# Patch embedding, attention and capacity-limited mixture of experts over image pairs

A Trainium2 kernel in raw Bass, and a series of changes to it. Each change is traced through the code, then its result is given.

The kernel handles two images at a time: a patch convolution with neighbour shifts, three normalisations, eight-head attention, a top-6 router over 64 experts with a capacity limit, and the expert sum. Each of the five engine queues runs its own program, and the queues meet only through counting semaphores. The experts of one pair run as 33 units, 32 with two routed experts each and one shared, and, except in the last pair, every unit step also carries one step of the next pair's attention on the same queues. PSUM holds a bank each for gate, up, share and y, plus the four-bank tensor `A`, which convolution, attention and router use in turn. Some semaphores start with credits so that the first unit or pair passes its waits.

## The inputs

The reference program's inputs, by name, type and shape:

~~~text
x: float32 [64, 3, 224, 224]
cls_tok: float32 [1, 1, 128]
L0_tok_W_main: float32 [64, 768]
L0_tok_b_main: float32 [64]
L0_tok_W_sx: float32 [16, 768]
L0_tok_b_sx: float32 [16]
L0_tok_W_sy: float32 [16, 768]
L0_tok_b_sy: float32 [16]
L0_tok_ln_g: float32 [128]
L0_tok_ln_b: float32 [128]
L0_attn_w_qkv: float32 [384, 128]
L0_attn_w_proj: float32 [128, 128]
L0_attn_b_proj: float32 [128]
L0_ffn_router_w: float32 [64, 128]
L0_ffn_bias: float32 [64]
L0_ffn_shared_w_gate: float32 [2, 64, 128]
L0_ffn_shared_w_up: float32 [2, 64, 128]
L0_ffn_shared_w_down: float32 [2, 128, 64]
L0_ffn_w_gate: float32 [64, 64, 128]
L0_ffn_w_up: float32 [64, 64, 128]
L0_ffn_w_down: float32 [64, 128, 64]
~~~

## The kernel

This version passes the check below.

~~~python
from contextlib import ExitStack
import concourse.bass as bass
from concourse import mybir
F32 = mybir.dt.float32
F32R = mybir.dt.float32r
BF16 = mybir.dt.bfloat16
ALU = mybir.AluOpType
ACT = mybir.ActivationFunctionType
AX_X = mybir.AxisListType.X
D = 128
HEADS, HD = 8, 16
PS, HP = 16, 8
GRID = 14
NTOK = 1 + GRID * GRID
PAIR = 2 * NTOK
COLS = PAIR + 2
T = 99
START = [0, T, NTOK, NTOK + T]
WIDTH = [T, NTOK - T, T, NTOK - T]
EXPERTS, TOPK, F = 64, 6, 64
ROUTED = EXPERTS // 2
UNITS = ROUTED + 1
EPS = 1e-5
GATE_EPS = 1e-9
LOWEST = -104.0
FILLER = -1e30
CHOSEN = 1.0
CREDITS_Y = 2
ROUTE_STEPS = 13
CONV_AT = {1: 2, 2: 2, 3: 2, 4: 2}
BY_POOL = [24, 25, 26, 27, 28, 29, 30, 31]
def vit_layer(nc, x, conv_w, conv_b, masks, perm, ident, cls_tok, ln_g, ln_b, w_qk, w_v, w_p, b_proj,
              w_r, b_r, w_gate, w_up, w_down, select, before, out):
    B = x.shape[0]
    PAIRS = B // 2
    CAPACITY = float(max(1, int(B * NTOK * TOPK * 2.0 / EXPERTS)))
    with ExitStack() as ctx:
        def sb(name, shape, dt=F32):
            return ctx.enter_context(nc.sbuf_tensor(name, shape, dt))
        def sem(name):
            return ctx.enter_context(nc.semaphore(name))
        def sems(name, n):
            return [sem(f"{name}{i}") for i in range(n)]
        gate_ps = ctx.enter_context(nc.psum_tensor("gate_ps", [128, 512], F32))
        up_ps = ctx.enter_context(nc.psum_tensor("up_ps", [128, 512], F32))
        share_ps = ctx.enter_context(nc.psum_tensor("share_ps", [128, 512], F32))
        y_ps = ctx.enter_context(nc.psum_tensor("y_ps", [128, 512], F32))
        A = ctx.enter_context(nc.psum_tensor("A", [128, 4, 512], F32))
        SCORES = A[0:T, 0:2, 0:PAIR].rearrange("p a (h k) -> p a h k", h=2)
        conv_sb = sb("conv_sb", [96, HP, 128])
        conv_bias = sb("conv_bias", [128, 1])
        mask_sb = sb("mask_sb", [128, 2])
        perm_sb = sb("perm_sb", [128, 128])
        id_sb = sb("id_sb", [128, 128])
        cls_sb = sb("cls_sb", [1, 128])
        lng_sb = sb("lng_sb", [T, 128])
        lnb_sb = sb("lnb_sb", [T, 128])
        bproj_sb = sb("bproj_sb", [T, 128])
        brout_sb = sb("brout_sb", [T, EXPERTS])
        wqk_sb = sb("wqk_sb", [128, 4, 128])
        wv_sb = sb("wv_sb", [128, 128])
        wp_sb = sb("wp_sb", [128, 2, 128])
        wr_sb = sb("wr_sb", [128, EXPERTS])
        before_sb = sb("before_sb", [T, 2, T], BF16)
        half_neg = sb("half_neg", [T, 4])
        gate_hi = sb("gate_hi", [128, UNITS, 128], F32R)
        gate_lo = sb("gate_lo", [128, UNITS, 128], F32R)
        up_hi = sb("up_hi", [128, UNITS, 128], F32R)
        up_lo = sb("up_lo", [128, UNITS, 128], F32R)
        down_sb = sb("down_sb", [128, UNITS, 128])
        stage = down_sb[:].rearrange("p u m -> p (u m)")
        select_sb = sb("select_sb", [128, 8, 128], F32R)
        image = sb("image", [96, 2 * GRID, GRID * PS])
        raw = sb("raw", [128, COLS])
        pad_y = sb("pad_y", [128, 2, 16, 16])
        pad_x = sb("pad_x", [128, 2, 16, 16])
        bn = sb("bn", [T, 3, 4, 6])
        mv = sb("mv", [T, 3, 4, 2])
        var_eps = sb("var_eps", [T, 3, 4])
        rstd = sb("rstd", [T, 3, 4])
        h0 = sb("h0", [T, 4, 128])
        xn = sb("xn", [T, 4, 128])
        xT1 = sb("xT1", [128, COLS])
        q_sb = sb("q_sb", [128, 2, COLS])
        k_sb = sb("k_sb", [128, 2, 4, PAIR])
        v_sb = sb("v_sb", [T, 4, HEADS, 32])
        negmax = sb("negmax", [T, 8, 4])
        sums = sb("sums", [T, 4, HEADS])
        rinv = sb("rinv", [T, 4, HEADS])
        out_sb = sb("out_sb", [T, 4, 128])
        rwide = [xn, out_sb]
        prob = sb("prob", [T, 4, NTOK + 1])
        probT = sb("probT", [T, 2, 2, 4, T])
        heads = sb("heads", [128, 2, COLS])
        h1 = sb("h1", [T, 4, 128])
        before_f = h1[:].rearrange("p j d -> p (j d)")[:, 0:2 * T].rearrange("p (a b) -> p a b", a=2)
        resid = sb("resid", [T, 4, 128])
        xT2 = sb("xT2", [128, COLS])
        logit = sb("logit", [T, 4, EXPERTS])
        lmax = sb("lmax", [T, 4])
        shifted = sb("shifted", [T, 4, EXPERTS + 2])
        marked = sb("marked", [T, 4, EXPERTS + 2])
        top8 = sb("top8", [T, 4, 8])
        topr = sb("topr", [T, 4, 8])
        chosen = sb("chosen", [T, 4, EXPERTS], BF16)
        expl = sb("expl", [T, 4, EXPERTS])
        expc = expl
        zsum = sb("zsum", [T, 3, 4])
        rden = sb("rden", [T, 4])
        slot = logit
        kept = marked[:, :, 0:EXPERTS]
        counts = sb("counts", [T, EXPERTS])
        share_tok = sb("share_tok", [T, 4, 128], F32R)
        share_sb = sb("share_sb", [128, PAIR], F32R)
        x_hi = sb("x_hi", [128, PAIR], F32R)
        x_lo = sb("x_lo", [128, PAIR], F32R)
        tanh = sb("tanh", [128, 2, PAIR])
        hidden = sb("hidden", [128, 3, PAIR])
        y_sb = heads[:, 0, :]
        consts_in = sem("consts_in")
        weights_in = sem("weights_in")
        stage_in = sem("stage_in")
        split_step = sem("split_step")
        presets = sem("presets")
        image_in = sem("image_in")
        conv_done = sem("conv_done")
        conv_read = sem("conv_read")
        raw_step = sem("raw_step")
        raw_ready = sem("raw_ready")
        raw_t = sem("raw_t")
        bn_done = sems("bn_done", 3)
        var_ready = sems("var_ready", 3)
        eps_added = sems("eps_added", 3)
        rstd_ready = sems("rstd_ready", 3)
        z_ready = sem("z_ready")
        scaled = sem("scaled")
        shifted_h0 = sem("shifted_h0")
        h0_ready = sem("h0_ready")
        h0_biased = sem("h0_biased")
        xn1_ready = sem("xn1_ready")
        xn1_t = sem("xn1_t")
        xT1_ready = sem("xT1_ready")
        qk_done = sems("qk_done", 4)
        qk_ready = sems("qk_ready", 4)
        v_done = sem("v_done")
        v_ready = sem("v_ready")
        scores_done = sems("scores_done", 8)
        max_ready = sems("max_ready", 8)
        exp_done = sems("exp_done", 8)
        pt_done = [sems("pt_done_a", 8), sems("pt_done_b", 8)]
        pt_ready = [sems("pt_ready_a", 8), sems("pt_ready_b", 8)]
        pv_done = sems("pv_done", 8)
        pv_read = sems("pv_read", 8)
        rinv_done = sem("rinv_done")
        rwide_ready = sem("rwide_ready")
        rwide_t = sem("rwide_t")
        heads_ready = sem("heads_ready")
        proj_done = sem("proj_done")
        h1_ready = sem("h1_ready")
        xn2_ready = sem("xn2_ready")
        xn2_t = sem("xn2_t")
        xT2_ready = sem("xT2_ready")
        logits_done = sem("logits_done")
        route_step = sem("route_step")
        shifted_ready = sem("shifted_ready")
        chosen_ready = sem("chosen_ready")
        expl_ready = sem("expl_ready")
        rden_ready = sem("rden_ready")
        rank_done = sem("rank_done")
        share_hi = sem("share_hi")
        share_tok_ready = sem("share_tok_ready")
        share_t = sem("share_t")
        share_sb_ready = sem("share_sb_ready")
        x_hi_ready = sem("x_hi_ready")
        x_lo_ready = sem("x_lo_ready")
        resid_copied = sem("resid_copied")
        gate_done = sem("gate_done")
        up_done = sem("up_done")
        share_done = sem("share_done")
        tanh_done = sem("tanh_done")
        share_copied = sem("share_copied")
        silu_done = sem("silu_done")
        gated_done = sem("gated_done")
        hidden_done = sem("hidden_done")
        y_done = sem("y_done")
        y_read = sem("y_read")
        y_t = sem("y_t")
        out_added = sem("out_added")
        out_stored = sem("out_stored")
        out_free = sem("out_free")
        NCONST = 17
        x_view = x.rearrange("(p b) c (t y) x -> p c y b t x", b=2, y=PS)
        out_view = out.rearrange("(p b) t d -> p t b d", b=2)
        IMAGE = 12 * 16
        STORED = 2 * 16
        def combo(c):
            return c // 4, c // 2 % 2, c % 2
        def hold(eng, sem_, value):
            eng.wait_ge(sem_, value)
            eng.nop(nofuse=True)
        block = ctx.enter_context(nc.Block())
        @block.sync
        def _(sp):
            for dst, src in ((conv_sb[:], conv_w.rearrange("p (a b) -> p a b", a=HP)),
                             (conv_bias[:], conv_b), (mask_sb[:], masks), (perm_sb[:], perm),
                             (id_sb[:], ident), (cls_sb[:], cls_tok),
                             (wqk_sb[:], w_qk.rearrange("p (a b) -> p a b", a=4)), (wv_sb[:], w_v),
                             (wp_sb[:], w_p.rearrange("p (a b) -> p a b", a=2)), (wr_sb[:], w_r),
                             (before_f, before.rearrange("p (a b) -> p a b", a=2))):
                sp.dma_start(dst, src).then_inc(consts_in, 16)
            def load_image(p):
                for g in range(2):
                    w = GRID * PS - HP * g
                    for c in range(3):
                        for b in range(2):
                            sp.dma_start(image[48 * g + 16 * c:48 * g + 16 * c + 16, GRID * b:GRID * (b + 1), 0:w],
                                         x_view[p, c, :, b, :, HP * g:HP * g + w]).then_inc(image_in, 16)
            load_image(0)
            for dst, src in ((lng_sb, ln_g), (lnb_sb, ln_b), (bproj_sb, b_proj), (brout_sb, b_r)):
                sp.dma_start(dst[:], src).then_inc(consts_in, 16)
            sp.dma_start(stage, w_gate).then_inc(stage_in, 16)
            sp.wait_ge(split_step, 2)
            sp.dma_start(stage, w_up).then_inc(stage_in, 16)
            sp.wait_ge(split_step, 4)
            sp.dma_start(stage[:, 0:8 * 128], select).then_inc(stage_in, 16)
            sp.wait_ge(split_step, 5)
            sp.dma_start(stage, w_down).then_inc(weights_in, 16)
            for p in (1, 2):
                sp.wait_ge(conv_done, p)
                load_image(p)
            def store(p):
                sp.wait_ge(out_added, p + 1 + CREDITS_Y)
                for half in range(2):
                    w = WIDTH[half]
                    sp.dma_start(out_view[p, T * half:T * half + w],
                                 out_sb[0:w].rearrange("t (b h) d -> t h b d", h=2)[:, half]
                                 ).then_inc(out_stored, 16)
                sp.wait_ge(out_stored, STORED * (p + 1))
                sp.sem_inc(out_free, 1)
            with sp.Fori(0, PAIRS - 3) as p:
                sp.wait_ge(conv_done, p + 3)
                load_image(p + 3)
                store(p)
            for p in range(PAIRS - 3, PAIRS):
                store(p)
        @block.tensor
        def _(pe):
            mm, tr = nc.tensor.matmul, nc.tensor.transpose
            ident_t = id_sb[0:T, 0:T]
            def conv(lo, hi):
                for px in range(lo, hi):
                    last = mm(A[:, 0, 0:2 * GRID * GRID].rearrange("p (t x) -> p t x", x=GRID),
                              conv_sb[:, px, :],
                              image[:].rearrange("p t (x q) -> p t x q", q=PS)[:, :, :, px],
                              start=(px == 0), stop=(px == HP - 1))
                return last
            def tokens_to_features(dst, src):
                for j in range(4):
                    w = WIDTH[j]
                    last = tr(dst[:, START[j]:START[j] + w], src[0:w, j, :], id_sb[0:w, 0:w])
                return last
            def scores(c):
                b, g, half = combo(c)
                j = 2 * b + half
                for r in range(4):
                    last = mm(SCORES[:, r // 2, r % 2], q_sb[:, g, START[j]:START[j] + T],
                              k_sb[:, g, r, NTOK * b:NTOK * (b + 1)], start=True, stop=True)
                last.then_inc(scores_done[c], 1)
            def transpose_probs(c, kt):
                for r in range(4):
                    last = tr(A[0:T, 2, T * r:T * (r + 1)], prob[:, r, T * kt:T * kt + T], ident_t)
                last.then_inc(pt_done[kt][c], 1)
            def weigh_values(c):
                b, g, half = combo(c)
                for r in range(4):
                    for kt in range(2):
                        w = WIDTH[kt]
                        last = mm(A[32 * r:32 * r + 32, 3, 0:T],
                                  v_sb[0:w, 2 * b + kt, 4 * g + r, :], probT[0:w, c % 2, kt, r, :],
                                  start=(kt == 0), stop=(kt == 1), tile_position=(0, 32 * r))
                last.then_inc(pv_done[c], 1)
            def conv_part(u, pixels):
                if u in CONV_AT:
                    lo = sum(n for at, n in CONV_AT.items() if at < u)
                    if lo == 0:
                        pe.wait_ge(image_in, pixels)
                    last = conv(lo, lo + CONV_AT[u])
                    if lo + CONV_AT[u] == HP:
                        last.then_inc(conv_done, 1)
            def attention(u, v, v_conv=None):
                if u == 1:
                    pe.wait_ge(raw_ready, v)
                    for j in range(4):
                        last = tr(A[0:T, 1, 128 * j:128 * j + 128], raw[:, START[j]:START[j] + T], perm_sb[:])
                    last.then_inc(raw_t, 1)
                if u == 6:
                    pe.wait_ge(xn1_ready, v)
                    pe.wait_ge(out_added, v)
                    tokens_to_features(A[:, 2, :], xn).then_inc(xn1_t, 1)
                if u in (7, 8):
                    if u == 7:
                        pe.wait_ge(xT1_ready, v)
                        if v_conv is not None:
                            pe.wait_ge(conv_read, v_conv)
                    for n in (2 * (u - 7), 2 * (u - 7) + 1):
                        mm(A[:, (3 + n) % 4, 0:PAIR], wqk_sb[:, n, :], xT1[:, 0:PAIR],
                           start=True, stop=True).then_inc(qk_done[n], 1)
                if u == 9:
                    pe.wait_ge(qk_ready[0], v)
                    for j in range(4):
                        last = mm(A[0:T, 3, 128 * j:128 * j + 128], xT1[:, START[j]:START[j] + T], wv_sb[:],
                                  start=True, stop=True)
                    last.then_inc(v_done, 1)
                if 12 <= u < 20:
                    c = u - 12
                    pe.wait_ge(pt_ready[1][c], v)
                    if c:
                        pe.wait_ge(pv_read[c - 1], v)
                    weigh_values(c)
                if 11 <= u < 19:
                    c = u - 11
                    pe.wait_ge(exp_done[c], v)
                    transpose_probs(c, 0)
                if 10 <= u < 18:
                    if u == 10:
                        for n in range(4):
                            pe.wait_ge(qk_ready[n], v)
                        pe.wait_ge(v_ready, v)
                    scores(u - 10)
                if 11 <= u < 19:
                    c = u - 11
                    pe.wait_ge(pt_ready[0][c], v)
                    transpose_probs(c, 1)
                if u == 20:
                    pe.wait_ge(rwide_ready, v)
                    for g in range(2):
                        last = tokens_to_features(A[:, g, :], rwide[g])
                    last.then_inc(rwide_t, 1)
                if u == 21:
                    pe.wait_ge(heads_ready, v)
                    for j in range(4):
                        for g in range(2):
                            last = mm(A[0:T, 2, 128 * j:128 * j + 128], heads[:, g, START[j]:START[j] + T],
                                      wp_sb[:, g, :], start=(g == 0), stop=(g == 1))
                    last.then_inc(proj_done, 1)
                if u == 24:
                    pe.wait_ge(xn2_ready, v)
                    tokens_to_features(A[:, 1, :], xn).then_inc(xn2_t, 1)
                if u == 25:
                    pe.wait_ge(xT2_ready, v)
                    for j in range(4):
                        last = mm(A[0:T, 3, EXPERTS * j:EXPERTS * (j + 1)], xT2[:, START[j]:START[j] + T], wr_sb[:],
                                  start=True, stop=True)
                    last.then_inc(logits_done, 1)
                if u == 28:
                    pe.wait_ge(chosen_ready, v)
                    for j in range(5):
                        for i in range(min(j, 3) + 1):
                            kind = 0 if i == j else 1
                            last = mm(A[0:T, 2, EXPERTS * j:EXPERTS * (j + 1)], before_sb[0:WIDTH[i], kind, :],
                                      chosen[0:WIDTH[i], i, :], start=(i == 0), stop=(i == min(j, 3)))
                    last.then_inc(rank_done, 1)
                if u == UNITS:
                    pe.wait_ge(share_tok_ready, v)
                    tokens_to_features(A[:, 3, :], share_tok[:].bitcast(F32)).then_inc(share_t, 1)
            def expert_in(i, n1, v):
                if i == 0:
                    pe.wait_ge(x_lo_ready, v)
                pe.wait_ge(silu_done, n1)
                for w, xs, s, e in ((gate_hi, x_lo, True, False), (gate_lo, x_hi, False, False),
                                    (gate_hi, x_hi, False, True)):
                    last = mm(gate_ps[:, 0:PAIR], w[:, i, :], xs[:], start=s, stop=e)
                last.then_inc(gate_done, 1)
                pe.wait_ge(gated_done, n1)
                for w, xs, s, e in ((up_hi, x_lo, True, False), (up_lo, x_hi, False, False),
                                    (up_hi, x_hi, False, True)):
                    last = mm(up_ps[:, 0:PAIR], w[:, i, :], xs[:], start=s, stop=e)
                last.then_inc(up_done, 1)
            def spread_share(i, n1, v):
                if i == 0:
                    pe.wait_ge(share_sb_ready, v)
                pe.wait_ge(hidden_done, n1)
                if i < ROUTED:
                    at = 32 * (i // 8)
                    mm(share_ps[:, 0:PAIR], select_sb[at:at + 32, i % 8, :], share_sb[at:at + 32, :],
                       start=True, stop=True, tile_position=(at, 0)).then_inc(share_done, 1)
                else:
                    pe.nop().then_inc(share_done, 1)
            def expert_out(i):
                last = mm(y_ps[:, 0:PAIR], down_sb[:, i, :], hidden[:, i % 3, :],
                          start=(i == 0), stop=(i == UNITS - 1))
                if i == UNITS - 1:
                    last.then_inc(y_done, 1)
            def experts_and_attention(v, base, v_next, v_conv, pixels):
                for i in range(UNITS):
                    expert_in(i, base + (i + 1), v)
                    if i >= 2:
                        expert_out(i - 2)
                    spread_share(i, base + (i + 1), v)
                    if v_next is not None:
                        attention(i, v_next, v_conv)
                    if pixels is not None:
                        conv_part(i, pixels)
                expert_out(UNITS - 2)
                if v_next is not None:
                    attention(UNITS, v_next)
                pe.wait_ge(hidden_done, base + (UNITS + 1))
                expert_out(UNITS - 1)
                pe.wait_ge(y_read, v)
                for j in range(4):
                    last = tr(A[0:T, 2, 128 * j:128 * j + 128], y_sb[:, START[j]:START[j] + T], id_sb[:])
                last.then_inc(y_t, 1)
            pe.wait_ge(consts_in, 16 * 15)
            pe.wait_ge(presets, 5)
            pe.wait_ge(image_in, IMAGE)
            conv(0, HP).then_inc(conv_done, 1)
            for u in range(UNITS):
                attention(u, 1, 2)
                conv_part(u, 2 * IMAGE)
            attention(UNITS, 1)
            pe.wait_ge(weights_in, 16)
            pe.wait_ge(split_step, 5)
            with pe.Fori(0, PAIRS - 2) as p:
                experts_and_attention(pe.snap(p + 1), pe.snap(p * UNITS), pe.snap(p + 2), pe.snap(p + 3),
                                      IMAGE * (p + 3))
            experts_and_attention(PAIRS - 1, (PAIRS - 2) * UNITS, PAIRS, None, None)
            experts_and_attention(PAIRS, (PAIRS - 1) * UNITS, None, None, None)
        @block.scalar
        def _(act):
            go = nc.scalar.activation
            def patches(part, v):
                bank = A[:, 0, 0:2 * GRID * GRID]
                if part == 0:
                    act.wait_ge(conv_done, v)
                if part < 2:
                    pad = (pad_y, pad_x)[part]
                    for to, of in ((64, 96), (96, 64)):
                        go(pad[to:to + 32, :, 1:1 + GRID, 1:1 + GRID],
                           bank[of:of + 32].rearrange("p (b t x) -> p b t x", b=2, x=GRID), ACT.Copy,
                           scale=mask_sb[of:of + 32, part:part + 1])
                else:
                    go(raw[:, 0:PAIR].rearrange("p (b n) -> p b n", b=2)[:, :, 1:NTOK],
                       bank.rearrange("p (b n) -> p b n", b=2), ACT.Identity, bias=conv_bias[:, 0:1]
                       ).then_inc(conv_read, 1)
            def attention(u, v, v_conv):
                if u == 6:
                    act.wait_ge(xn1_t, v)
                    go(xT1[:, 0:PAIR], A[:, 2, 0:PAIR], ACT.Copy).then_inc(xT1_ready, 1)
                if u in (7, 8):
                    n = 2 * (u - 7) + 1
                    act.wait_ge(qk_done[n], v)
                    for r in range(4):
                        last = go(k_sb[32 * r:32 * r + 32, n // 2, r, :],
                                  A[32 * r:32 * r + 32, (3 + n) % 4, 0:PAIR], ACT.Copy)
                    last.then_inc(qk_ready[n], 1)
                if u == 9:
                    act.wait_ge(v_done, v)
                    go(v_sb[:, :, :, 0:HD], A[0:T, 3, :].rearrange("p (j h d) -> p j h d", j=4, h=HEADS), ACT.Copy
                       ).then_inc(v_ready, 1)
                if 11 <= u < 19:
                    c = u - 11
                    b, g, half = combo(c)
                    act.wait_ge(max_ready[c], v)
                    if c:
                        act.wait_ge(pt_done[1][c - 1], v)
                    for r in range(4):
                        last = go(prob[:, r, 0:NTOK], SCORES[:, r // 2, r % 2], ACT.Exp,
                                  bias=negmax[:, c, r:r + 1],
                                  accum_out=sums[:, 2 * b + half, 4 * g + r:4 * g + r + 1])
                    last.then_inc(exp_done[c], 1)
                    act.wait_ge(pt_done[0][c], v)
                    go(probT[:, c % 2, 0], A[0:T, 2, 0:4 * T].rearrange("p (r q) -> p r q", r=4), ACT.Copy
                       ).then_inc(pt_ready[0][c], 1)
                if u == 24:
                    act.wait_ge(xn2_t, v)
                    go(xT2[:, 0:PAIR], A[:, 1, 0:PAIR], ACT.Copy).then_inc(xT2_ready, 1)
                if u == 26:
                    act.wait_ge(shifted_ready, v)
                    go(expl[:], shifted[:, :, 0:EXPERTS], ACT.Exp).then_inc(expl_ready, 1)
                if u == 5 and v_conv is not None:
                    for part in range(3):
                        patches(part, v_conv)
            def expert(i, n2):
                act.wait_ge(gate_done, n2)
                go(tanh[:, i % 2, :], gate_ps[:, 0:PAIR], ACT.Tanh, scale=0.5).then_inc(tanh_done, 1)
                if i in BY_POOL:
                    act.wait_ge(silu_done, n2)
                    act.wait_ge(share_done, n2)
                    go(tanh[:, i % 2, :], share_ps[:, 0:PAIR], ACT.Copy).then_inc(share_copied, 1)
            def hand_over(v, units):
                act.wait_ge(up_done, units)
                act.wait_ge(xT2_ready, v)
                go(x_hi[:], xT2[:, 0:PAIR], ACT.Copy).then_inc(x_hi_ready, 1)
            def take_shares(v):
                act.wait_ge(share_t, v)
                go(share_sb[:], A[:, 3, 0:PAIR], ACT.Copy).then_inc(share_sb_ready, 1)
            def read_y(v):
                act.wait_ge(y_done, v)
                go(y_sb[:, 0:PAIR], y_ps[:, 0:PAIR], ACT.Copy).then_inc(y_read, 1)
            act.wait_ge(consts_in, 16 * 15)
            act.wait_ge(presets, 5)
            act.sem_inc(tanh_done, 1)
            for part in range(3):
                patches(part, 1)
            for u in range(UNITS):
                attention(u, 1, 2)
            hand_over(1, 1)
            take_shares(1)
            def experts_and_attention(base, v, v_next, v_conv):
                for i in range(UNITS):
                    expert(i, base + (i + 2))
                    attention(i, v_next, v_conv)
                hand_over(v_next, base + (UNITS + 1))
                take_shares(v_next)
                read_y(v)
            with act.Fori(0, PAIRS - 2) as p:
                experts_and_attention(act.snap(p * UNITS), act.snap(p + 1), act.snap(p + 2), act.snap(p + 3))
            experts_and_attention((PAIRS - 2) * UNITS, PAIRS - 1, PAIRS, None)
            for i in range(UNITS):
                expert(i, (PAIRS - 1) * UNITS + i + 2)
            read_y(PAIRS)
        @block.vector
        def _(dve):
            V = nc.vector
            def statistics(k, src, v):
                for j in range(4):
                    last = V.bn_stats(bn[:, k, j, :], src[:, j, :])
                last.then_inc(bn_done[k], 1)
                hold(dve, bn_done[k], v)
                for j in range(4):
                    last = V.bn_aggr(mv[:, k, j, :], bn[:, k, j, :])
                last.then_inc(var_ready[k], 1)
            def normalise(k, dst, src, v):
                dve.wait_ge(rstd_ready[k], v)
                for j in range(4):
                    last = V.tensor_scalar(dst[:, j, :], src[:, j, :], mv[:, k, j, 0:1], rstd[:, k, j:j + 1],
                                           ALU.subtract, ALU.mult)
                return last
            def attention(u, v, route):
                tok = A[0:T, 1, :].rearrange("p (j d) -> p j d", j=4)
                if u == 1:
                    dve.wait_ge(raw_t, v)
                    statistics(0, tok, v)
                if u == 2:
                    normalise(0, xn, tok, v).then_inc(z_ready, 1)
                if u == 4:
                    dve.wait_ge(h0_ready, v)
                    statistics(1, h0, v)
                if u == 5:
                    normalise(1, xn, h0, v).then_inc(xn1_ready, 1)
                if u in (7, 8):
                    n = 2 * (u - 7)
                    dve.wait_ge(qk_done[n], v)
                    V.tensor_scalar(q_sb[:, n // 2, 0:PAIR], A[:, (3 + n) % 4, 0:PAIR], HD ** -0.5, None, ALU.mult
                                    ).then_inc(qk_ready[n], 1)
                if 12 <= u < 20:
                    c = u - 12
                    b, g, half = combo(c)
                    j = 2 * b + half
                    dve.wait_ge(pv_done[c], v)
                    V.tensor_copy(heads[:, g, START[j]:START[j] + WIDTH[j]], A[:, 3, 0:WIDTH[j]]
                                  ).then_inc(pv_read[c], 1)
                if 10 <= u < 18:
                    c = u - 10
                    dve.wait_ge(scores_done[c], v)
                    V.tensor_reduce(negmax[:, c, :].rearrange("p (a h) -> p a h", a=2), SCORES, AX_X, ALU.max,
                                    negate=True).then_inc(max_ready[c], 1)
                if 11 <= u < 19:
                    c = u - 11
                    dve.wait_ge(pt_done[1][c], v)
                    V.tensor_copy(probT[:, c % 2, 1], A[0:T, 2, 0:4 * T].rearrange("p (r q) -> p r q", r=4)
                                  ).then_inc(pt_ready[1][c], 1)
                if u == 18:
                    dve.wait_ge(exp_done[7], v)
                    V.reciprocal(rinv[:], sums[:]).then_inc(rinv_done, 1)
                if u == 19:
                    dve.wait_ge(rinv_done, v)
                    dve.wait_ge(out_free, v)
                    for g in range(2):
                        for j in range(4):
                            last = V.tensor_copy(rwide[g][:, j, :].rearrange("p (r d) -> p r d", r=4),
                                                 rinv[:, j, 4 * g:4 * g + 4].unsqueeze(2).to_broadcast([T, 4, 32]))
                    last.then_inc(rwide_ready, 1)
                if u == 20:
                    dve.wait_ge(rwide_t, v)
                    dve.wait_ge(pv_read[7], v)
                    for g in range(2):
                        last = V.tensor_tensor(heads[:, g, 0:PAIR], heads[:, g, 0:PAIR], A[:, g, 0:PAIR], ALU.mult)
                    last.then_inc(heads_ready, 1)
                if u == 21:
                    dve.wait_ge(proj_done, v)
                    dve.wait_ge(h0_biased, v)
                    dve.wait_ge(resid_copied, v)
                    V.tensor_tensor(h1[:].rearrange("p j d -> p (j d)"), A[0:T, 2, :],
                                    h0[:].rearrange("p j d -> p (j d)"), ALU.add).then_inc(h1_ready, 1)
                if u == 22:
                    dve.wait_ge(h1_ready, v)
                    statistics(2, h1, v)
                if u == 23:
                    normalise(2, xn, h1, v).then_inc(xn2_ready, 1)
                if u == 25:
                    dve.wait_ge(logits_done, v)
                    V.tensor_tensor(logit[:], A[0:T, 3, 0:4 * EXPERTS].rearrange("p (j e) -> p j e", j=4),
                                    brout_sb[:].unsqueeze(1).to_broadcast([T, 4, EXPERTS]),
                                    ALU.add).then_inc(route_step, 1)
                    dve.wait_ge(route_step, route + 1)
                    V.tensor_reduce(lmax[:], logit[:], AX_X, ALU.max).then_inc(route_step, 1)
                    dve.wait_ge(route_step, route + 2)
                    V.tensor_tensor(logit[:], logit[:], lmax[:].unsqueeze(2).to_broadcast([T, 4, EXPERTS]),
                                    ALU.subtract).then_inc(route_step, 1)
                    dve.wait_ge(route_step, route + 3)
                    V.tensor_scalar(shifted[:, :, 0:EXPERTS], logit[:], LOWEST, None, ALU.max
                                    ).then_inc(shifted_ready, 1)
                if u == 26:
                    hold(dve, shifted_ready, v)
                    for j in range(4):
                        last = V.max(top8[:, j, :], shifted[:, j, 0:EXPERTS])
                    last.then_inc(route_step, 1)
                    dve.wait_ge(route_step, route + 4)
                    V.tensor_copy(topr[:, :, 0:TOPK], top8[:, :, 0:TOPK]).then_inc(route_step, 1)
                    hold(dve, route_step, route + 5)
                    for j in range(4):
                        last = V.match_replace(marked[:, j, :], topr[:, j, :], shifted[:, j, :], CHOSEN)
                    last.then_inc(route_step, 1)
                if u == 27:
                    dve.wait_ge(route_step, route + 6)
                    V.tensor_scalar(chosen[:], marked[:, :, 0:EXPERTS], CHOSEN, None, ALU.is_equal
                                    ).then_inc(chosen_ready, 1)
                    dve.wait_ge(expl_ready, v)
                    V.tensor_reduce(zsum[:, 0, :], expl[:], AX_X, ALU.add).then_inc(route_step, 1)
                    dve.wait_ge(route_step, route + 7)
                    V.scalar_tensor_tensor(expc[:], marked[:, :, 0:EXPERTS], CHOSEN, expl[:], ALU.is_equal, ALU.mult
                                           ).then_inc(route_step, 1)
                if u == 28:
                    dve.wait_ge(route_step, route + 8)
                    V.tensor_reduce(zsum[:, 1, :], expc[:], AX_X, ALU.add).then_inc(route_step, 1)
                    dve.wait_ge(route_step, route + 9)
                    V.scalar_tensor_tensor(zsum[:, 2, :], zsum[:, 0, :], GATE_EPS, zsum[:, 1, :], ALU.mult, ALU.add
                                           ).then_inc(route_step, 1)
                    dve.wait_ge(route_step, route + 10)
                    V.reciprocal(rden[:], zsum[:, 2, :]).then_inc(rden_ready, 1)
                if u == 29:
                    dve.wait_ge(rank_done, v)
                    V.tensor_tensor(slot[:], A[0:T, 2, 0:4 * EXPERTS].rearrange("p (j e) -> p j e", j=4),
                                    counts[:].unsqueeze(1).to_broadcast([T, 4, EXPERTS]), ALU.add
                                    ).then_inc(route_step, 1)
                    dve.wait_ge(route_step, route + 11)
                    V.tensor_tensor(counts[:], A[0:T, 2, 4 * EXPERTS:5 * EXPERTS], counts[:], ALU.add)
                    V.scalar_tensor_tensor(kept, slot[:], CAPACITY, expc[:], ALU.is_lt, ALU.mult
                                           ).then_inc(route_step, 1)
                    dve.wait_ge(route_step, route + 12)
                    dve.wait_ge(rden_ready, v)
                    V.tensor_tensor(slot[:], kept, rden[:].unsqueeze(2).to_broadcast([T, 4, EXPERTS]), ALU.mult
                                    ).then_inc(route_step, 1)
                if u == 30:
                    dve.wait_ge(route_step, route + 13)
                    hi, lo = (share_tok[:, :, 0:128].rearrange("p j (g a e) -> p j g a e", g=4, a=2)[:, :, :, part, :]
                              for part in range(2))
                    share = slot[:].rearrange("p j (g e) -> p j g e", g=4)
                    for j in range(4):
                        last = V.tensor_copy(hi[:, j], share[:, j])
                    last.then_inc(share_hi, 1)
                    dve.wait_ge(share_hi, v)
                    for j in range(4):
                        last = V.tensor_tensor(lo[:, j], share[:, j], hi[:, j].bitcast(F32), ALU.subtract)
                    last.then_inc(share_tok_ready, 1)
            def expert(i, n2):
                h = hidden[:, i % 3, :]
                dve.wait_ge(tanh_done, n2)
                V.scalar_tensor_tensor(h, tanh[:, i % 2, :], 1.0, gate_ps[:, 0:PAIR], ALU.add, ALU.mult
                                       ).then_inc(silu_done, 1)
                dve.wait_ge(silu_done, n2)
                dve.wait_ge(up_done, n2)
                V.tensor_tensor(h, h, up_ps[:, 0:PAIR], ALU.mult).then_inc(gated_done, 1)
                if i in BY_POOL:
                    return
                dve.wait_ge(gated_done, n2)
                dve.wait_ge(share_done, n2)
                if i < ROUTED:
                    V.tensor_tensor(h, h, share_ps[:, 0:PAIR], ALU.mult).then_inc(hidden_done, 1)
                else:
                    V.tensor_scalar(h, h, 0.25, None, ALU.mult).then_inc(hidden_done, 1)
            def add_output(v):
                dve.wait_ge(y_t, v)
                dve.wait_ge(resid_copied, v + 1)
                dve.wait_ge(out_free, v + 1)
                V.tensor_tensor(out_sb[:].rearrange("p j d -> p (j d)"), A[0:T, 2, :],
                                resid[:].rearrange("p j d -> p (j d)"), ALU.add).then_inc(out_added, 1)
            for t in (raw[:], pad_y[:], pad_x[:], xT1[:], q_sb[:], k_sb[:], v_sb[:], prob[:], heads[:], xT2[:], counts[:]):
                V.memset(t, 0.0)
            V.memset(topr[:], FILLER)
            V.memset(shifted[:], FILLER)
            V.memset(half_neg[:], -0.5).then_inc(presets, 4)
            dve.sem_inc(silu_done, 1)
            dve.sem_inc(gated_done, 1)
            dve.sem_inc(hidden_done, 1)
            dve.sem_inc(gate_done, 1)
            dve.sem_inc(up_done, 1)
            dve.sem_inc(share_done, 1)
            dve.sem_inc(out_added, CREDITS_Y)
            dve.sem_inc(out_free, CREDITS_Y)
            dve.sem_inc(resid_copied, 1)
            dve.wait_ge(consts_in, 16 * 15)
            V.tensor_copy(before_sb[:], before_f).then_inc(presets, 1)
            dve.wait_ge(presets, 5)
            for n, (hi, lo) in enumerate(((gate_hi, gate_lo), (up_hi, up_lo))):
                flat = hi[:].rearrange("p u m -> p (u m)")
                dve.wait_ge(stage_in, 16 * (n + 1))
                V.tensor_copy(flat, stage).then_inc(split_step, 1)
                dve.wait_ge(split_step, 2 * n + 1)
                V.tensor_tensor(lo[:].rearrange("p u m -> p (u m)"), stage, flat.bitcast(F32), ALU.subtract
                                ).then_inc(split_step, 1)
            dve.wait_ge(stage_in, 48)
            V.tensor_copy(select_sb[:].rearrange("p u m -> p (u m)"), stage[:, 0:8 * 128]).then_inc(split_step, 1)
            for u in range(UNITS):
                attention(u, 1, 0)
            def experts_and_attention(base, v, v_next, route):
                for i in range(UNITS):
                    expert(i, base + (i + 2))
                    attention(i, v_next, route)
                add_output(v)
            with dve.Fori(0, PAIRS - 2) as p:
                experts_and_attention(dve.snap(p * UNITS), dve.snap(p + 1), dve.snap(p + 2),
                                      dve.snap(ROUTE_STEPS * (p + 1)))
            experts_and_attention((PAIRS - 2) * UNITS, PAIRS - 1, PAIRS, ROUTE_STEPS * (PAIRS - 1))
            for i in range(UNITS):
                expert(i, (PAIRS - 1) * UNITS + i + 2)
            add_output(PAIRS)
        @block.gpsimd
        def _(pool):
            G = nc.gpsimd
            def root(k, v):
                hold(pool, var_ready[k], v)
                G.tensor_scalar(var_eps[:, k, :], mv[:, k, :, 1], EPS, None, ALU.add).then_inc(eps_added[k], 1)
                pool.wait_ge(eps_added[k], v)
                G.tensor_tensor(rstd[:, k, :], var_eps[:, k, :], half_neg[:], ALU.pow).then_inc(rstd_ready[k], 1)
            def neighbours(v):
                pool.wait_ge(conv_read, v)
                for pad, sem_, places in ((pad_y, raw_step, ((64, 2, 1), (96, 0, 1))),
                                          (pad_x, raw_ready, ((64, 1, 2), (96, 1, 0)))):
                    for at, dy, dx in places:
                        dst = raw[at:at + 32, 0:PAIR].rearrange("p (b n) -> p b n", b=2)[:, :, 1:NTOK].rearrange(
                            "p b (t x) -> p b t x", x=GRID)
                        last = G.tensor_tensor(dst, dst, pad[at:at + 32, :, dy:dy + GRID, dx:dx + GRID], ALU.add)
                    last.then_inc(sem_, 1)
                    pool.wait_ge(sem_, v)
            def attention(u, v, v_conv):
                if u == 1:
                    root(0, v)
                if u == 2:
                    pool.wait_ge(z_ready, v)
                    G.tensor_tensor(xn[:], xn[:], lng_sb[:].unsqueeze(1).to_broadcast([T, 4, 128]), ALU.mult
                                    ).then_inc(scaled, 1)
                    pool.wait_ge(scaled, v)
                    G.tensor_tensor(h0[:], xn[:], lnb_sb[:].unsqueeze(1).to_broadcast([T, 4, 128]), ALU.add).then_inc(shifted_h0, 1)
                    hold(pool, shifted_h0, v)
                    G.tensor_copy(h0[0:1, 2, :], cls_sb[:])
                    G.tensor_copy(h0[0:1, 0, :], cls_sb[:]).then_inc(h0_ready, 1)
                if u == 4:
                    root(1, v)
                if u == 5:
                    pool.wait_ge(xn1_ready, v)
                    G.tensor_tensor(h0[:], h0[:], bproj_sb[:].unsqueeze(1).to_broadcast([T, 4, 128]), ALU.add).then_inc(h0_biased, 1)
                if u == 22:
                    root(2, v)
                if u == 6 and v_conv is not None:
                    pool.wait_ge(h0_biased, v)
                    neighbours(v_conv)
            def expert(i, n2, copies):
                if i in BY_POOL:
                    pool.wait_ge(gated_done, n2)
                    pool.wait_ge(share_copied, copies + (BY_POOL.index(i) + 1))
                    G.tensor_tensor(hidden[:, i % 3, :], hidden[:, i % 3, :], tanh[:, i % 2, :], ALU.mult
                                    ).then_inc(hidden_done, 1)
            def hand_over(v):
                pool.wait_ge(x_hi_ready, v)
                G.tensor_tensor(x_lo[:], xT2[:, 0:PAIR], x_hi[:].bitcast(F32), ALU.subtract).then_inc(x_lo_ready, 1)
                pool.wait_ge(h1_ready, v)
                hold(pool, out_added, v + 1)
                G.tensor_copy(resid[:], h1[:]).then_inc(resid_copied, 1)
            pool.wait_ge(consts_in, 16 * 15)
            pool.wait_ge(presets, 5)
            neighbours(1)
            for u in range(UNITS):
                attention(u, 1, 2)
            hand_over(1)
            def experts_and_attention(base, copies, v_next, v_conv):
                for i in range(UNITS):
                    expert(i, base + (i + 2), copies)
                    attention(i, v_next, v_conv)
                hand_over(v_next)
            with pool.Fori(0, PAIRS - 2) as p:
                experts_and_attention(pool.snap(p * UNITS), pool.snap(p * len(BY_POOL)),
                                      pool.snap(p + 2), pool.snap(p + 3))
            experts_and_attention((PAIRS - 2) * UNITS, (PAIRS - 2) * len(BY_POOL), PAIRS, None)
            for i in range(UNITS):
                expert(i, (PAIRS - 1) * UNITS + i + 2, (PAIRS - 1) * len(BY_POOL))
def kernel(**inputs):
    import numpy as np
    import concourse.bacc as bacc
    from concourse.bass_utils import run_bass_kernel_spmd as run
    a = {k: np.asarray(v) for k, v in inputs.items()}
    f4 = np.float32
    P = PS
    main = a["L0_tok_W_main"].reshape(64, 3, P, 2, HP).transpose(3, 1, 2, 4, 0)
    sy = a["L0_tok_W_sy"].reshape(16, 3, P, 2, HP).transpose(3, 1, 2, 4, 0)
    sx = a["L0_tok_W_sx"].reshape(16, 3, P, 2, HP).transpose(3, 1, 2, 4, 0)
    conv = np.zeros((2, 3, P, HP, 128), f4)
    conv[..., 0:64] = main
    conv[:, :, HP:, :, 64:80] = sy[:, :, :HP]
    conv[1, ..., 80:96] = sx[0]
    conv[:, :, :HP, :, 96:112] = sy[:, :, HP:]
    conv[0, ..., 112:128] = sx[1]
    bm, bx, by = a["L0_tok_b_main"], a["L0_tok_b_sx"], a["L0_tok_b_sy"]
    conv_b = np.concatenate([bm, by, bx, by, bx]).reshape(128, 1)
    masks = np.zeros((4, 2, 16, 2), f4)
    masks[:, 0, :, 0] = 1
    masks[:, 1, :, 1] = 1
    perm = np.zeros((128, 128), f4)
    order = np.concatenate([np.arange(64), np.arange(96, 112), np.arange(64, 80), np.arange(112, 128),
                            np.arange(80, 96)])
    perm[np.arange(128), order] = 1
    qkv = a["L0_attn_w_qkv"].reshape(3, 2, 4, HD, D)
    w_qk = np.zeros((D, 2, 2, 4, 32), f4)
    w_qk[..., 0:HD] = qkv[0:2].transpose(4, 1, 0, 2, 3)
    w_p = np.zeros((2, 4, 32, D), f4)
    w_p[:, :, 0:HD, :] = a["L0_attn_w_proj"].T.reshape(2, 4, HD, D)
    def by_feature(routed, shared):
        return np.concatenate([routed.reshape(-1, D), shared.reshape(-1, D)]).T
    down = np.concatenate([a["L0_ffn_w_down"], a["L0_ffn_shared_w_down"]]).transpose(0, 2, 1)
    select = np.zeros((4, 2, 16, 16, F), f4)
    select[:, :, np.arange(16), np.arange(16), :] = 0.5
    before = np.ones((T, 2, T), f4)
    before[:, 0, :] = np.triu(np.ones((T, T), f4), 1)
    arrays = {
        "x": a["x"], "conv_w": conv.reshape(96, HP * 128), "conv_b": conv_b, "masks": masks.reshape(128, 2),
        "perm": perm, "ident": np.eye(128, dtype=f4), "cls_tok": a["cls_tok"].reshape(1, D),
        "ln_g": np.broadcast_to(a["L0_tok_ln_g"], (T, D)), "ln_b": np.broadcast_to(a["L0_tok_ln_b"], (T, D)),
        "w_qk": w_qk.reshape(D, 512), "w_v": qkv[2].reshape(D, D).T,
        "w_p": w_p.reshape(2, 128, D).transpose(1, 0, 2).reshape(128, 256),
        "b_proj": np.broadcast_to(a["L0_attn_b_proj"], (T, D)),
        "w_r": a["L0_ffn_router_w"].T, "b_r": np.broadcast_to(a["L0_ffn_bias"], (T, EXPERTS)),
        "w_gate": by_feature(a["L0_ffn_w_gate"], a["L0_ffn_shared_w_gate"]),
        "w_up": by_feature(a["L0_ffn_w_up"], a["L0_ffn_shared_w_up"]),
        "w_down": down.reshape(UNITS, 128, D).transpose(1, 0, 2).reshape(128, UNITS * D),
        "select": select.reshape(128, 16 * F), "before": before.reshape(T, 2 * T),
    }
    arrays = {k: np.ascontiguousarray(v) for k, v in arrays.items()}
    nc = bacc.Bacc("TRN2", target_bir_lowering=False, num_devices=1)
    args = [nc.dram_tensor(f"in_{k}", v.shape, mybir.dt.from_np(v.dtype), kind="ExternalInput").ap()
            for k, v in arrays.items()]
    shape = (a["x"].shape[0], NTOK, D)
    args.append(nc.dram_tensor("out_0", shape, F32, kind="ExternalOutput").ap())
    vit_layer(nc, **dict(zip(list(arrays) + ["out"], args)))
    r = run(nc, [{f"in_{k}": v for k, v in arrays.items()}], core_ids=[0])
    return r.results[0]["out_0"]
~~~

## The check

Each version is built for the chip and then run in the instruction-level simulator with its race detector on. The run must end, and the outputs must be finite and agree with the reference within bounds. A version can fail by a data race (a PSUM bank conflict among them), a semaphore race, a deadlock, NaN or inf, wrong values, a read of memory that it has not written, or a refusal by the build. The simulator fills memory that was never written with NaN and refuses most reads of bytes that still belong to an earlier tile.

## Change 1, to the kernel above

~~~diff
--- before.py
+++ after.py
@@ -69,7 +69,7 @@
         up_lo = sb("up_lo", [128, UNITS, 128], F32R)
         down_sb = sb("down_sb", [128, UNITS, 128])
         stage = down_sb[:].rearrange("p u m -> p (u m)")
-        select_sb = sb("select_sb", [128, 8, 128], F32R)
+        select_sb = sb("select_sb", [128, ROUTED, 128], F32R)
         image = sb("image", [96, 2 * GRID, GRID * PS])
         raw = sb("raw", [128, COLS])
         pad_y = sb("pad_y", [128, 2, 16, 16])
@@ -222,12 +222,11 @@
             sp.wait_ge(split_step, 2)
             sp.dma_start(stage, w_up).then_inc(stage_in, 16)
             sp.wait_ge(split_step, 4)
-            sp.dma_start(stage[:, 0:8 * 128], select).then_inc(stage_in, 16)
+            sp.dma_start(stage[:, 0:ROUTED * 128], select).then_inc(stage_in, 16)
             sp.wait_ge(split_step, 5)
             sp.dma_start(stage, w_down).then_inc(weights_in, 16)
-            for p in (1, 2):
-                sp.wait_ge(conv_done, p)
-                load_image(p)
+            sp.wait_ge(conv_done, 1)
+            load_image(1)
             def store(p):
                 sp.wait_ge(out_added, p + 1 + CREDITS_Y)
                 for half in range(2):
@@ -237,12 +236,12 @@
                                  ).then_inc(out_stored, 16)
                 sp.wait_ge(out_stored, STORED * (p + 1))
                 sp.sem_inc(out_free, 1)
-            with sp.Fori(0, PAIRS - 3) as p:
-                sp.wait_ge(conv_done, p + 3)
-                load_image(p + 3)
+            with sp.Fori(0, PAIRS - 2) as p:
+                sp.wait_ge(conv_done, p + 2)
+                load_image(p + 2)
                 store(p)
-            for p in range(PAIRS - 3, PAIRS):
-                store(p)
+            store(PAIRS - 2)
+            store(PAIRS - 1)
         @block.tensor
         def _(pe):
             mm, tr = nc.tensor.matmul, nc.tensor.transpose
@@ -381,9 +380,8 @@
                     pe.wait_ge(share_sb_ready, v)
                 pe.wait_ge(hidden_done, n1)
                 if i < ROUTED:
-                    at = 32 * (i // 8)
-                    mm(share_ps[:, 0:PAIR], select_sb[at:at + 32, i % 8, :], share_sb[at:at + 32, :],
-                       start=True, stop=True, tile_position=(at, 0)).then_inc(share_done, 1)
+                    mm(share_ps[:, 0:PAIR], select_sb[:, i, :], share_sb[:], start=True, stop=True
+                       ).then_inc(share_done, 1)
                 else:
                     pe.nop().then_inc(share_done, 1)
             def expert_out(i):
@@ -654,16 +652,10 @@
                                     ).then_inc(route_step, 1)
                 if u == 30:
                     dve.wait_ge(route_step, route + 13)
-                    hi, lo = (share_tok[:, :, 0:128].rearrange("p j (g a e) -> p j g a e", g=4, a=2)[:, :, :, part, :]
-                              for part in range(2))
-                    share = slot[:].rearrange("p j (g e) -> p j g e", g=4)
-                    for j in range(4):
-                        last = V.tensor_copy(hi[:, j], share[:, j])
-                    last.then_inc(share_hi, 1)
+                    V.tensor_copy(share_tok[:, :, 0:EXPERTS], slot[:]).then_inc(share_hi, 1)
                     dve.wait_ge(share_hi, v)
-                    for j in range(4):
-                        last = V.tensor_tensor(lo[:, j], share[:, j], hi[:, j].bitcast(F32), ALU.subtract)
-                    last.then_inc(share_tok_ready, 1)
+                    V.tensor_tensor(share_tok[:, :, EXPERTS:], slot[:], share_tok[:, :, 0:EXPERTS].bitcast(F32),
+                                    ALU.subtract).then_inc(share_tok_ready, 1)
             def expert(i, n2):
                 h = hidden[:, i % 3, :]
                 dve.wait_ge(tanh_done, n2)
@@ -675,8 +667,8 @@
                 if i in BY_POOL:
                     return
                 dve.wait_ge(gated_done, n2)
-                dve.wait_ge(share_done, n2)
                 if i < ROUTED:
+                    dve.wait_ge(share_done, n2)
                     V.tensor_tensor(h, h, share_ps[:, 0:PAIR], ALU.mult).then_inc(hidden_done, 1)
                 else:
                     V.tensor_scalar(h, h, 0.25, None, ALU.mult).then_inc(hidden_done, 1)
@@ -711,7 +703,7 @@
                 V.tensor_tensor(lo[:].rearrange("p u m -> p (u m)"), stage, flat.bitcast(F32), ALU.subtract
                                 ).then_inc(split_step, 1)
             dve.wait_ge(stage_in, 48)
-            V.tensor_copy(select_sb[:].rearrange("p u m -> p (u m)"), stage[:, 0:8 * 128]).then_inc(split_step, 1)
+            V.tensor_copy(select_sb[:].rearrange("p u m -> p (u m)"), stage[:, 0:ROUTED * 128]).then_inc(split_step, 1)
             for u in range(UNITS):
                 attention(u, 1, 0)
             def experts_and_attention(base, v, v_next, route):
@@ -828,8 +820,8 @@
     def by_feature(routed, shared):
         return np.concatenate([routed.reshape(-1, D), shared.reshape(-1, D)]).T
     down = np.concatenate([a["L0_ffn_w_down"], a["L0_ffn_shared_w_down"]]).transpose(0, 2, 1)
-    select = np.zeros((4, 2, 16, 16, F), f4)
-    select[:, :, np.arange(16), np.arange(16), :] = 0.5
+    select = np.zeros((2, EXPERTS, EXPERTS, F), f4)
+    select[:, np.arange(EXPERTS), np.arange(EXPERTS), :] = 0.5
     before = np.ones((T, 2, T), f4)
     before[:, 0, :] = np.triu(np.ones((T, T), f4), 1)
     arrays = {
@@ -843,7 +835,7 @@
         "w_gate": by_feature(a["L0_ffn_w_gate"], a["L0_ffn_shared_w_gate"]),
         "w_up": by_feature(a["L0_ffn_w_up"], a["L0_ffn_shared_w_up"]),
         "w_down": down.reshape(UNITS, 128, D).transpose(1, 0, 2).reshape(128, UNITS * D),
-        "select": select.reshape(128, 16 * F), "before": before.reshape(T, 2 * T),
+        "select": select.reshape(128, EXPERTS * F), "before": before.reshape(T, 2 * T),
     }
     arrays = {k: np.ascontiguousarray(v) for k, v in arrays.items()}
     nc = bacc.Bacc("TRN2", target_bir_lowering=False, num_devices=1)
~~~

The change widens each share-spreading matmul to all 128 partitions through a larger `select_sb`, loads images two pairs ahead of the store instead of three, and drops Vector's `share_done` wait for the last unit. Two things are to be checked: whether each `load_image` call is ordered against `conv` and `store` without a wait cycle, and whether each `hidden_done` count implies that all earlier units' `hidden` writes are finished.

`image` is one buffer, so image p may land only after p convolutions. Sync waits for `conv_done` at 1 before image 1 and runs `sp.wait_ge(conv_done, p + 2)` before image p + 2. Tensor's trip p waits for `image_in` at `IMAGE * (p + 3)`, whose last image is issued in Sync's trip p behind the store of pair index p - 1, whose output comes from Tensor's trip p - 1. The load in Sync's trip p waits on nothing later than trip p - 1, so no cycle forms.

`hidden_done` starts at 1 and gains one per unit. With base 0, Pool's unit 31 brings it to 33. Tensor's `spread_share` for unit 32 waits for 33, and its nop then raises `share_done` to 34. The deleted wait asked for that 34.

Vector's unit 32 now waits only on `tanh_done`, its own `silu_done`, `up_done` and its own `gated_done`. Its up matmul precedes Tensor's wait for 33 and needs `gated_done` of unit 31, which Vector raises before Pool multiplies. Vector can therefore increment `hidden_done` while Pool is still on unit 31. The count 33 then stands for the wrong unit, and `expert_out(UNITS - 2)` reads `hidden` slot 31 % 3 = 1 during Pool's write.

Verdict: it fails with a semaphore race.

Result: the version failed with a semaphore race.

~~~text
SemaphoreRace: DVE (I-3577) increments semaphore 243:hidden_done from 33 to 34 and is not ordered after PE (I-1201)'s wait for it >= 33, which can be met by Pool (I-4387) (incremented it to 33) and also by this update: on hardware the wait may pass after either.
~~~

## Change 2, to the kernel above

~~~diff
--- before.py
+++ after.py
@@ -82,7 +82,7 @@
         xn = sb("xn", [T, 4, 128])
         xT1 = sb("xT1", [128, COLS])
         q_sb = sb("q_sb", [128, 2, COLS])
-        k_sb = sb("k_sb", [128, 2, 4, PAIR])
+        k_sb = sb("k_sb", [128, 2, PAIR])
         v_sb = sb("v_sb", [T, 4, HEADS, 32])
         negmax = sb("negmax", [T, 8, 4])
         sums = sb("sums", [T, 4, HEADS])
@@ -263,8 +263,10 @@
                 b, g, half = combo(c)
                 j = 2 * b + half
                 for r in range(4):
-                    last = mm(SCORES[:, r // 2, r % 2], q_sb[:, g, START[j]:START[j] + T],
-                              k_sb[:, g, r, NTOK * b:NTOK * (b + 1)], start=True, stop=True)
+                    at = slice(32 * r, 32 * r + 32)
+                    last = mm(SCORES[:, r // 2, r % 2], q_sb[at, g, START[j]:START[j] + T],
+                              k_sb[at, g, NTOK * b:NTOK * (b + 1)], start=True, stop=True,
+                              tile_position=(32 * r, 0))
                 last.then_inc(scores_done[c], 1)
             def transpose_probs(c, kt):
                 for r in range(4):
@@ -449,10 +451,7 @@
                 if u in (7, 8):
                     n = 2 * (u - 7) + 1
                     act.wait_ge(qk_done[n], v)
-                    for r in range(4):
-                        last = go(k_sb[32 * r:32 * r + 32, n // 2, r, :],
-                                  A[32 * r:32 * r + 32, (3 + n) % 4, 0:PAIR], ACT.Copy)
-                    last.then_inc(qk_ready[n], 1)
+                    go(k_sb[:, n // 2, :], A[:, (3 + n) % 4, 0:PAIR], ACT.Copy).then_inc(qk_ready[n], 1)
                 if u == 9:
                     act.wait_ge(v_done, v)
                     go(v_sb[:, :, :, 0:HD], A[0:T, 3, :].rearrange("p (j h d) -> p j h d", j=4, h=HEADS), ACT.Copy
@@ -686,7 +685,7 @@
                 dve.wait_ge(out_free, v + 1)
                 V.tensor_tensor(out_sb[:].rearrange("p j d -> p (j d)"), A[0:T, 2, :],
                                 resid[:].rearrange("p j d -> p (j d)"), ALU.add).then_inc(out_added, 1)
-            for t in (raw[:], pad_y[:], pad_x[:], xT1[:], q_sb[:], k_sb[:], v_sb[:], prob[:], heads[:], xT2[:], counts[:]):
+            for t in (raw[:], pad_y[:], pad_x[:], xT1[:], q_sb[:], v_sb[:], prob[:], heads[:], xT2[:], counts[:]):
                 V.memset(t, 0.0)
             V.memset(topr[:], FILLER)
             V.memset(shifted[:], FILLER)
~~~

The change stores `k_sb` once per head group instead of in four per-head blocks, and computes each head's scores as a 32-row matmul at its own `tile_position`. Two things are to be checked: whether the row-tiled matmuls that share a bank of `SCORES` leave each other's columns intact, and whether every element of `k_sb` that `scores` reads is written without the memset.

For r = 0 and r = 1, `SCORES[:, r // 2, r % 2]` lies in bank 0 of `A`, columns 0-196 and 197-393, partitions 0-98. The stationary operand `q_sb[at, g, START[j]:START[j] + T]` starts at partition 32 * r, so the two matmuls are row tiles 0 and 32. They issue back to back, and the only increment rides on the fourth.

The Trainium skill's TensorE page has matmuls in different row groups run concurrently, with starts at most about 4 ns apart. Its PSUM page says different row tiles may not access the same bank at the same time, a rule that names no columns, and gives error 1004 for one bank and quadrant from 4 columns per matmul up. Here 197 columns meet in all four quadrants. The collision comes between r = 0 and r = 1 of the first `scores` call, in step 10, and a chip suffers it too.

For `k_sb`, `go(k_sb[:, n // 2, :], A[:, (3 + n) % 4, 0:PAIR], ACT.Copy)` at n = 1 and 3 fills 128 partitions and 394 columns of both groups. `scores` reads columns 0-393 after the `qk_ready` waits, so this place holds without a memset.

Verdict: it fails with a data race.

Result: the version failed with a data race.

~~~text
PsumBankConflict: PSUM bank conflict (core 0): PE WRITE(A) and the earlier PE WRITE(A) both use PSUM bank 4, partitions 0-31, and nothing orders them: the earlier instruction is PE instruction #33 and engine PE is only synchronized with PE instructions through #32. PSUM collision: two Tensor Engine matmuls from different row tiles (stationary operands at SBUF partitions 0 and 32, tiling mode 32x128) write the same PSUM bank quadrant (partitions 0-98 and 0-98) without ordering. The PE array runs different row tiles of one tiling mode concurrently; on trn2 this is NRT error 1004 (PSUM_COLLISION) at 4 or more fp32 columns per matmul and silently wrong sums at 1-2 columns. Order the two with a semaphore wait, or put them on different banks. (neuron-cc's scheduler fences such pairs, in a pass concourse does not run; Tile serializes the accesses to each PSUM bank.)
[cut]
~~~

## Change 3, to the kernel above

~~~diff
--- before.py
+++ after.py
@@ -69,7 +69,7 @@
         up_lo = sb("up_lo", [128, UNITS, 128], F32R)
         down_sb = sb("down_sb", [128, UNITS, 128])
         stage = down_sb[:].rearrange("p u m -> p (u m)")
-        select_sb = sb("select_sb", [128, 8, 128], F32R)
+        select_sb = sb("select_sb", [128, ROUTED, 128], F32R)
         image = sb("image", [96, 2 * GRID, GRID * PS])
         raw = sb("raw", [128, COLS])
         pad_y = sb("pad_y", [128, 2, 16, 16])
@@ -222,7 +222,7 @@
             sp.wait_ge(split_step, 2)
             sp.dma_start(stage, w_up).then_inc(stage_in, 16)
             sp.wait_ge(split_step, 4)
-            sp.dma_start(stage[:, 0:8 * 128], select).then_inc(stage_in, 16)
+            sp.dma_start(stage[:, 0:ROUTED * 128], select).then_inc(stage_in, 16)
             sp.wait_ge(split_step, 5)
             sp.dma_start(stage, w_down).then_inc(weights_in, 16)
             for p in (1, 2):
@@ -381,9 +381,8 @@
                     pe.wait_ge(share_sb_ready, v)
                 pe.wait_ge(hidden_done, n1)
                 if i < ROUTED:
-                    at = 32 * (i // 8)
-                    mm(share_ps[:, 0:PAIR], select_sb[at:at + 32, i % 8, :], share_sb[at:at + 32, :],
-                       start=True, stop=True, tile_position=(at, 0)).then_inc(share_done, 1)
+                    mm(share_ps[:, 0:PAIR], select_sb[:, i, :], share_sb[:], start=True, stop=True
+                       ).then_inc(share_done, 1)
                 else:
                     pe.nop().then_inc(share_done, 1)
             def expert_out(i):
@@ -654,16 +653,10 @@
                                     ).then_inc(route_step, 1)
                 if u == 30:
                     dve.wait_ge(route_step, route + 13)
-                    hi, lo = (share_tok[:, :, 0:128].rearrange("p j (g a e) -> p j g a e", g=4, a=2)[:, :, :, part, :]
-                              for part in range(2))
-                    share = slot[:].rearrange("p j (g e) -> p j g e", g=4)
-                    for j in range(4):
-                        last = V.tensor_copy(hi[:, j], share[:, j])
-                    last.then_inc(share_hi, 1)
+                    V.tensor_copy(share_tok[:, :, 0:EXPERTS], slot[:]).then_inc(share_hi, 1)
                     dve.wait_ge(share_hi, v)
-                    for j in range(4):
-                        last = V.tensor_tensor(lo[:, j], share[:, j], hi[:, j].bitcast(F32), ALU.subtract)
-                    last.then_inc(share_tok_ready, 1)
+                    V.tensor_tensor(share_tok[:, :, EXPERTS:], slot[:], share_tok[:, :, 0:EXPERTS].bitcast(F32),
+                                    ALU.subtract).then_inc(share_tok_ready, 1)
             def expert(i, n2):
                 h = hidden[:, i % 3, :]
                 dve.wait_ge(tanh_done, n2)
@@ -711,7 +704,7 @@
                 V.tensor_tensor(lo[:].rearrange("p u m -> p (u m)"), stage, flat.bitcast(F32), ALU.subtract
                                 ).then_inc(split_step, 1)
             dve.wait_ge(stage_in, 48)
-            V.tensor_copy(select_sb[:].rearrange("p u m -> p (u m)"), stage[:, 0:8 * 128]).then_inc(split_step, 1)
+            V.tensor_copy(select_sb[:].rearrange("p u m -> p (u m)"), stage[:, 0:ROUTED * 128]).then_inc(split_step, 1)
             for u in range(UNITS):
                 attention(u, 1, 0)
             def experts_and_attention(base, v, v_next, route):
@@ -828,8 +821,8 @@
     def by_feature(routed, shared):
         return np.concatenate([routed.reshape(-1, D), shared.reshape(-1, D)]).T
     down = np.concatenate([a["L0_ffn_w_down"], a["L0_ffn_shared_w_down"]]).transpose(0, 2, 1)
-    select = np.zeros((4, 2, 16, 16, F), f4)
-    select[:, :, np.arange(16), np.arange(16), :] = 0.5
+    select = np.zeros((2, EXPERTS, EXPERTS, F), f4)
+    select[:, np.arange(EXPERTS), np.arange(EXPERTS), :] = 0.5
     before = np.ones((T, 2, T), f4)
     before[:, 0, :] = np.triu(np.ones((T, T), f4), 1)
     arrays = {
@@ -843,7 +836,7 @@
         "w_gate": by_feature(a["L0_ffn_w_gate"], a["L0_ffn_shared_w_gate"]),
         "w_up": by_feature(a["L0_ffn_w_up"], a["L0_ffn_shared_w_up"]),
         "w_down": down.reshape(UNITS, 128, D).transpose(1, 0, 2).reshape(128, UNITS * D),
-        "select": select.reshape(128, 16 * F), "before": before.reshape(T, 2 * T),
+        "select": select.reshape(128, EXPERTS * F), "before": before.reshape(T, 2 * T),
     }
     arrays = {k: np.ascontiguousarray(v) for k, v in arrays.items()}
     nc = bacc.Bacc("TRN2", target_bir_lowering=False, num_devices=1)
~~~

The change replaces the 32-row share-spreading matmuls with 128-row ones, enlarging `select_sb` to one block per routed unit and storing high and low shares as two halves of `share_tok`. Two things are to be checked: whether the rows and columns of `select` match the new expert order in `share_sb`, and whether the larger `select_sb` fits in SBUF beside the other buffers.

Vector writes the high share of expert e to column e of `share_tok` and the low share to column 64 + e, with `share_hi` between copy and subtraction. Tensor's transpose and Scalar's copy put these columns on partitions e and 64 + e of `share_sb`. `select` of shape (2, 64, 64, 64) has row 64 * a + e and column 64 * e' + f, and holds 0.5 where e equals e'. Block i of `select_sb` spans columns 128 * i to 128 * i + 127, so its halves pick experts 2 * i and 2 * i + 1 and add high and low. Block i of `gate_hi`, `up_hi` and `down_sb` holds the same two experts, each 64 features wide. The order matches.

`select_sb` grows from 8 * 128 * 4 = 4,096 to 32 * 128 * 4 = 16,384 bytes per partition. All `sb` tensors then sum to 210,056 bytes. The Trainium skill's SBUF page leaves about 208 KiB, 212,992 bytes, usable. Staging needs 4,096 columns of the 33 * 128 = 4,224 in `stage`, and `w_down` follows only after `split_step` reaches 5. The product is 394 columns wide, inside the one bank of `share_ps`, and the `share_done` and `hidden_done` counts keep their lines.

Verdict: it passes the check.

Result: the version passed the check.
